# A change to a kernel

A Trainium2 kernel in raw Bass for eight cores. Each change is traced through the code before it is run; then its result is given, and at the end why.

## The inputs

From the reference program:

~~~python
kernel_name = 'mk_conv_seq_d1_conv_nchw256_4ce75c'
_drawn_inputs = setup_inputs
def setup_inputs(seed: int = 0):
    np.random.seed(seed)
    _w = jnp.asarray
    def _rec_inputs():
        import jax
        import jax.numpy as jnp
        _gk = jax.random.key(seed)
        x = -0.0002928 + 1 * jax.random.normal(jax.random.fold_in(_gk, 1), (4, 256, 64, 64), jnp.float32)
        return x
    x = _rec_inputs()
    def _L0_conv_setup():
        import jax, jax.numpy as jnp
        import numpy as np
        EPS = 1e-05
        key = jax.random.key(seed)
        ks = jax.random.split(key, 6)
        B, C, H, W = (4, 256, 64, 64)
        Cr = C // 4
        return {'x': jax.random.normal(ks[0], (B, C, H, W), dtype=jnp.float32), 'gamma': jax.random.normal(ks[1], (1,), dtype=jnp.float32), 'w1': jax.random.normal(ks[2], (Cr, C), dtype=jnp.float32) * 0.05, 'b1': jax.random.normal(ks[3], (Cr,), dtype=jnp.float32) * 0.05, 'w2': jax.random.normal(ks[4], (C, Cr), dtype=jnp.float32) * 0.05, 'b2': jax.random.normal(ks[5], (C,), dtype=jnp.float32) * 0.05}
    _L0_conv_all = _L0_conv_setup()
    _L0_conv_in = {k: v for k, v in _L0_conv_all.items() if k in ('gamma', 'w1', 'b1', 'w2', 'b2', )}
    del _L0_conv_all
    return {
        "x": x,
        "L0_conv_gamma": _L0_conv_in["gamma"],
        "L0_conv_w1": _L0_conv_in["w1"],
        "L0_conv_b1": _L0_conv_in["b1"],
        "L0_conv_w2": _L0_conv_in["w2"],
        "L0_conv_b2": _L0_conv_in["b2"],
    }
def setup_inputs(seed=0):
    import zlib
    import numpy as np
    out = dict(_drawn_inputs(seed))
    spreads = {}
    factors = {'L0_conv_w1': 3.122}
    for name, (base, spread) in spreads.items():
        noise = np.random.default_rng([zlib.crc32(name.encode()), seed]).standard_normal(out[name].shape)
        drawn = base * np.exp(spread * noise) if base else spread * noise
        out[name] = jnp.asarray(drawn.astype(out[name].dtype))
    for name, factor in factors.items():
        out[name] = (out[name] * factor).astype(out[name].dtype)
    return out
~~~

## The kernel

This version passes the check below. Parts that the changes do not touch are left out, as marked.

~~~python
import math
from collections import namedtuple
from contextlib import ExitStack
import numpy as np
import concourse.bass as bass
from concourse import mybir
F32 = mybir.dt.float32
F16 = mybir.dt.float16
I32 = mybir.dt.int32
ALU = mybir.AluOpType
ACT = mybir.ActivationFunctionType
AX = mybir.AxisListType
CORES = 8
P = 128
# ... lines 15 to 26 stand in the diff
PAIR_TILES = 2
def block_order(NB):
    QB = NB // 2
    columns = [b for i in range(QB) for b in (i, QB + i)]
    return [columns[1], columns[0]] + columns[2:]
def tile_order(NB, NT, CH, slots):
    QB, QT = NB // 2, NT // 2
    tiles, accs = [], []
    v = o = 0
# ... lines 36 to 47 stand in the diff
        v += pv
        o += other
    def turn(b):
        for k in range(CH):
            add("turn", b, None, k)
    prepared = block_order(NB)
    turn(prepared[0])
    turn(prepared[1])
    for g in range((NT - QT) // GROUP):
        for q, blk in enumerate(b for i in range(QB) for b in (i, QB + i)):
            if g == 0 and 1 <= q and q + 1 < NB:
                turn(prepared[q + 1])
            inside = [c for c in range((blk - QB) * TPB, (blk - QB + 1) * TPB) if c >= 0]
            for t in range(GROUP):
                taken = tuple((c, unit[c, g]) for c in inside if c < g * GROUP)
                later = sorted({c // PAIR_TILES for c in inside if c >= (g + 1) * GROUP})
                kept = list(zip(later, sorted(free.pop() for _ in later)))
                unit.update({(g * GROUP + t, pair): slot for pair, slot in kept})
                add("other", QT + g * GROUP + t, blk, t, blk < QB, t == 0, t == GROUP - 1, kept=tuple(kept), taken=taken)
            if blk < QB:
                accs.append(blk)
            for c in inside:
                if c < g * GROUP:
# ... lines 71 to 76 left out
    for p in range(len(pairs) + 1):
        if p < len(pairs):
            i, j = pairs[p]
            for t in range(TPB):
                add("direct", i * TPB + t, j, t, True, t == 0, t == TPB - 1, pair=p)
            accs.append(j)
        if p >= 1:
            i, j = pairs[p - 1]
# ... lines 85 to 91 stand in the diff
        accs.append(i)
    return tiles, accs
def attention_gate_kernel(nc, xt, xq, gamma, w1t, b1, w2t, b2, out):
    NB, _, _, C = xt.shape
    N = NB * BLK
    NT = N // P
    QB, QT = NB // 2, NT // 2
    NQ = N // 2
    R = w1t.shape[1]
    CH = C // P
    assert CH == 2 and NB == 8 and GROUP == 2
    KEEP_SLOTS = 32
    KEEP_COLS = PAIR_TILES * P
    tiles, accs = tile_order(NB, NT, CH, KEEP_SLOTS)
    prepared = block_order(NB)
    place = {b: idx for idx, b in enumerate(prepared)}
    TILES = len(tiles)
    by_v = [tile for tile in tiles if tile.v is not None]
    turns = [tile for tile in tiles if tile.kind == "turn"]
    others = [tile for tile in tiles if tile.o is not None]
    ends = {tile.k: tile for tile in by_v if tile.last}
    keeping = {tile.k: n for n, tile in enumerate(tile for tile in tiles if tile.kept)}
    OTHERS = len(others)
    PER_GROUP = GROUP * NB
    GROUPS = OTHERS // PER_GROUP
    OWN0 = TILES - QB * TPB
    OWN_ACC0 = len(accs) - QB
    PAIR0 = others[-1].k + 1
    PAIRS = (OWN0 - PAIR0) // (2 * TPB)
# ... lines 121 to 127 stand in the diff
        def sb(name, shape, dt):
            return ctx.enter_context(nc.sbuf_tensor(name, shape, dt))
        def sem(name):
            return ctx.enter_context(nc.semaphore(name))
        xh = sb("xh", [P, CH, N], F16)
        xl = sb("xl", [P, CH, N], F16)
        xTh = sb("xTh", [P, NT, C], F16)
        xTl = sb("xTl", [P, NT, C], F16)
        store = sb("store", [P, EXP_SLOTS, BLK], F32)
        x_in = store[:, 0:NB * TPB * C // BLK, :].rearrange("p s n -> p (s n)").rearrange("p (i t c) -> p i t c", i=NB, t=TPB)
        y = store[:, 0:QB * CH, :].rearrange("p (j k) n -> p j k n", j=QB)
        wh = store[:, QB * CH:QB * CH + N // (2 * BLK), :].rearrange("p s n -> p (s n)").bitcast(F16)
# ... lines 140 to 146 stand in the diff
        xTn = keep[:, 0:TURN_SLOTS * TPB * C // KEEP_COLS, :].rearrange("p s n -> p (s n)").rearrange(
            "p (u t c) -> p u t c", u=TURN_SLOTS, t=TPB)
        s_mem = keep[:, 0:2 * TPB * BLK // KEEP_COLS, :].rearrange("p s n -> p (s n)").rearrange(
            "p (u t n) -> p u t n", u=2, t=TPB)
        t_ring = sb("t_ring", [P, EXPONENTS, BLK], F32)
        e_ring = sb("e_ring", [P, RING, BLK], F32)
        eh_ring = sb("eh_ring", [P, RING, BLK], F16)
        el_ring = sb("el_ring", [P, RING, BLK], F16)
        s_wide = eh_ring[:].rearrange("p i (t j) -> p i t j", t=TPB)
        searched = e_ring[:, 0:TPB * C // BLK, :].rearrange("p s n -> p (s n)").rearrange("p (t c) -> p t c", t=TPB)
        identf = sb("identf", [P, P], F32)
# ... lines 158 to 164 stand in the diff
        half = sb("half", [P, NT], F32)
        r0 = sb("r0", [P, NT], F32)
        r1 = sb("r1", [P, NT], F32)
        r2 = sb("r2", [P, NT], F32)
        r3 = sb("r3", [P, NT], F32)
        rs = sb("rs", [P, NT], F32)
        offset = sb("offset", [P, 2 * TPB], F32)
        d1 = sb("d1", [P, NT], F32)
        scol = sb("scol", [P, NT], F32)
        nbias = sb("nbias", [P, NT], F32)
        vmin = sb("vmin", [P, 1], F32)
        low = sb("low", [1, 1], F32)
        flag = sb("flag", [1, 1], I32)
        smax = sb("smax", [P, NB], F32)
        srow = sb("srow", [P, NT], F32)
# ... lines 180 to 185 stand in the diff
        w_pair = sb("w_pair", [P, NT, 2], F16)
        x_row = sb("x_row", [1, CH, C], F32)
        xsum = sb("xsum", [P, CH], F32)
        osum = sb("osum", [P, CH], F32)
# ... lines 190 to 192 left out
        pool_in = sb("pool_in", [P, CH], F32)
        w1T = sb("w1T", [P, CH, R], F32)
        w2T = sb("w2T", [R, C], F32)
        b1c = sb("b1c", [R, 1], F32)
        b2c = sb("b2c", [P, CH], F32)
        nb2 = sb("nb2", [P, CH], F32)
        gam = sb("gam", [P, 1], F32)
        hid = sb("hid", [R, 1], F32)
        ez = sb("ez", [P, CH], F32)
        ez1 = sb("ez1", [P, CH], F32)
# ... lines 203 to 214 stand in the diff
        x_ld = [sem(f"x_ld{i}") for i in range(NB)]
        par_in = sem("par_in")
        consts = sem("consts")
        par_done = sem("par_done")
# ... lines 219 to 228 left out
        xsum_done = sem("xsum_done")
# ... lines 230 to 247 left out
        s_ready = sem("s_ready")
        row_exp = sem("row_exp")
        sub_done = sem("sub_done")
        copy_done = sem("copy_done")
# ... lines 252 to 265 stand in the diff
        rchain = sem("rchain")
        wh_cast = sem("wh_cast")
        wl_cast = sem("wl_cast")
        wcol_ps = sem("wcol_ps")
        wh_done = sem("wh_done")
        wp_done = sem("wp_done")
# ... lines 272 to 280 left out
        y_pool = sem("y_pool")
        gated = sem("gated")
        y_out = sem("y_out")
# ... lines 284 to 292 stand in the diff
            eng.sem_inc(passed, 1)
        def copies_by(tile):
            if tile.pair is not None:
                return len(keeping) + tile.pair * TPB + tile.t + 1
            return len(keeping) + PAIRS * TPB + tile.blk * (TPB - 1) + min(tile.t + 1, TPB - 1)
        def cols(blk):
            return slice(blk * BLK, (blk + 1) * BLK)
        @block.sync
        def _(sp):
            for i, b in enumerate(prepared):
                sp.dma_start(x_in[:, i], xt[b]).then_inc(x_ld[i], 16)
            sp.dma_start(w1T[:], w1t.rearrange("(k p) r -> p k r", p=P)).then_inc(par_in, 16)
            sp.dma_start(w2T[:], w2t).then_inc(par_in, 16)
            sp.dma_start(b1c[:], b1.rearrange("(r a) -> r a", a=1)).then_inc(par_in, 16)
# ... lines 307 to 321 left out
        @block.gpsimd
        def _(pool):
            nc.gpsimd.memset(identf[:], 0.0).then_inc(consts, 1)
# ... lines 325 to 331 stand in the diff
            def power(n):
                pool.wait_ge(ve_done, n + 1)
                s = slice(2 * n * TPB, 2 * (n + 1) * TPB)
                nc.gpsimd.tensor_tensor(r0[:, s], ve[:, s], half[:, s], ALU.pow).then_inc(pow_done, 1)
            def low_transposed(i):
                wait_apart(pool, (xTh_done, i + 1))
# ... lines 338 to 352 stand in the diff
            power(2)
            power(3)
            low_transposed(1)
# ... lines 356 to 365 stand in the diff
                nc.gpsimd.tensor_tensor(y[:, QB - 1, k, :], y[:, QB - 1, k, :], weight[:, cols(k)], ALU.add
                                        ).then_inc(y_pool, 1)
        @block.scalar
        def _(act):
            act.wait_ge(consts, 6)
            nc.scalar.copy(identh[:], identf[:]).then_inc(par_done, 1)
            def normalise(i):
                act.wait_ge(rs_done, 1)
                for t in range(TPB):
                    n = i * TPB + t
                    last = nc.scalar.activation(xTn[:, i, t, :], x_in[:, i, t, :], ACT.Identity, bias=offset[:, n:n + 1],
                                                scale=rs[:, n:n + 1])
                last.then_inc(norm_act, 1)
            def high_transposed(i):
                act.wait_ge(*normalised(i))
                n = prepared[i] * TPB
                nc.scalar.copy(xTh[:, n:n + TPB, :], xTn[:, i % TURN_SLOTS]).then_inc(xTh_done, 1)
            def high(tile):
                act.wait_ge(s_ready, tile.k + 1)
                nc.scalar.copy(xh[:, tile.t, cols(tile.row)], ps[:, tile.bank, :]).then_inc(xh_done, 1)
            def shifts(i):
                act.wait_ge(turned_ps, i + 1)
                nc.scalar.copy(shift[:, cols(i)], ps[:, ACC + i, :]).then_inc(shift_done, 1)
            for i in range(2):
                normalise(i)
            for tile in tiles[:TURNED]:
# ... lines 392 to 396 left out
            nc.scalar.mul(nb2[:], b2c[:], -1.0).then_inc(par_done, 1)
            act.wait_ge(xs_ps, 1)
            nc.scalar.copy(x_row[:], ps[0:1, SUM_BANK, :].rearrange("p (t c) -> p t c", t=CH)).then_inc(xrow_done, 1)
# ... lines 400 to 402 left out
            def keep_rows(tile):
                if tile.o == PER_GROUP:
                    act.wait_ge(xTl_done, NB)
# ... lines 406 to 412 left out
                to = keep[:, slot:slot + step * (n - 1) + 1:step, :]
                frm = ps[:, tile.bank, a:a + n * KEEP_COLS].rearrange("p (s n) -> p s n", s=n)
                nc.scalar.copy(to, frm).then_inc(copy_done, 1)
            def row_exps(tile):
                g = tile.o // PER_GROUP
                act.wait_ge(s_ready, tile.k + 1)
                if tile.v is not None:
                    act.wait_ge(sub_done, tile.v + 1)
                if tile.o >= EXP_SLOTS:
                    act.wait_ge(w_done, tile.o - EXP_SLOTS + 1)
                elif tile.o < PER_GROUP:
                    act.wait_ge(*normalised(tile.o // 2))
                if g >= 2 and tile.o % PER_GROUP == 0:
                    act.wait_ge(zrow_done, g - 1)
                n = column(tile.row)
                nc.scalar.activation(store[:, tile.o % EXP_SLOTS, :], ps[:, tile.bank, :], ACT.Exp,
                                     bias=nbias[:, n:n + 1], scale=float(2.0 ** (-2 * XS)),
                                     accum_out=z_part[:, g % 2, tile.t, tile.blk:tile.blk + 1]).then_inc(row_exp, 1)
            def keep_scores(tile):
                act.wait_ge(s_ready, tile.k + 1)
                act.wait_ge(sub_done, tile.v + 1)
                if tile.pair is not None:
                    nc.scalar.copy(s_mem[:, tile.pair % 2, tile.t, :], ps[:, tile.bank, :]).then_inc(copy_done, 1)
                elif tile.t < TPB - 1:
                    later = slice((tile.t + 1) * P, BLK)
                    nc.scalar.copy(s_mem[:, tile.blk % 2, tile.t, later], ps[:, tile.bank, later]).then_inc(copy_done, 1)
            def exps(v):
                act.wait_ge(sub_done, v + 1)
                if v >= RING:
# ... lines 442 to 449 stand in the diff
                nc.scalar.copy(wh[:, cols(j)], weight[:, cols(j)]).then_inc(wh_cast, 1)
            for tile in tiles[TURNED:]:
                if tile.kind == "turn":
                    high(tile)
                    if tile.t == CH - 1 and place[tile.row] + 1 < NB:
                        high_transposed(place[tile.row] + 1)
                if tile.kind == "direct":
                    keep_scores(tile)
                if tile.v is not None:
                    exps(tile.v)
# ... lines 460 to 476 stand in the diff
            for k in range(CH):
                nc.scalar.activation(weight[:, cols(k)], cacc[:, k, cols(QB - 1)], ACT.Copy, scale=gcw[:, k:k + 1]
                                     ).then_inc(gated, 1)
        @block.vector
        def _(dve):
# ... lines 482 to 496 left out
            def guarded(n):
                dve.wait_ge(ag_done, 2 * (n + 1))
                s = slice(2 * n * TPB, 2 * (n + 1) * TPB)
                nc.vector.tensor_scalar(ve[:, s], mv[:, s, 1], EPS, None, ALU.add).then_inc(ve_done, 1)
            def inverse_roots(i, j):
                s = slice(i * TPB, j * TPB)
                dve.wait_ge(pow_done, j // 2)
                dve.wait_ge(ve_done, j // 2)
                chained(nc.vector.tensor_tensor(r1[:, s], r0[:, s], r0[:, s], ALU.mult))
                chained(nc.vector.tensor_tensor(r2[:, s], r1[:, s], ve[:, s], ALU.mult))
                chained(nc.vector.tensor_scalar(r3[:, s], r2[:, s], -0.5 * 2 ** XS, 1.5 * 2 ** XS, ALU.mult, ALU.add))
                chained(nc.vector.tensor_tensor(rs[:, s], r3[:, s], r0[:, s], ALU.mult))
            def tokens(to, i):
                for t in range(TPB):
                    n = i * TPB + t
                    last = nc.vector.tensor_scalar(to[:, t, :], x_in[:, i, t, :], mv[:, n, 0:1], rs[:, n:n + 1],
                                                   ALU.subtract, ALU.mult)
# ... lines 514 to 520 left out
            def low_channels(tile):
                dve.wait_ge(xh_done, place[tile.row] * CH + tile.t + 1)
                nc.vector.tensor_tensor(xl[:, tile.t, cols(tile.row)], ps[:, tile.bank, :], xh[:, tile.t, cols(tile.row)],
                                        ALU.subtract).then_inc(xl_done, 1)
            dve.wait_ge(consts, 6)
# ... lines 526 to 543 left out
            nc.vector.tensor_reduce(vmin[:], mv[:, :, 1], AX.X, ALU.min).then_inc(vmin_done, 1)
            for tile in tiles[:TURNED]:
                low_channels(tile)
            dve.wait_ge(ve_done, NB // 2)
# ... lines 548 to 551 left out
            nc.vector.tensor_reduce(low[:], ps[0:1, MIN_BANK, 0:P], AX.X, ALU.min).then_inc(fchain, 1)
# ... lines 553 to 560 left out
            with dve.If_ne(search, 0):
                dve.wait_ge(dchain, count[0])
                for i in range(NB):
# ... lines 564 to 567 left out
                    nc.vector.tensor_copy(xh[:, :, cols(prepared[i])], ps[:, ACC:ACC + CH, :]).then_inc(mx_xh, 1)
                for r in range(NT):
# ... lines 570 to 575 left out
                    nc.vector.tensor_reduce(srow[:, n:n + 1], smax[:], AX.X, ALU.max).then_inc(mx_chain, 1)
# ... lines 577 to 579 left out
                nc.vector.tensor_scalar(scol[:], srow[:], 2.0 ** (-2 * XS), -ES * math.log(2.0), ALU.mult, ALU.add
                                        ).then_inc(mx_chain, 1)
                dve.wait_ge(mx_chain, NT + 2)
# ... lines 583 to 587 left out
            def sub(tile):
                dve.wait_ge(s_ready, tile.k + 1)
                if tile.o is not None and tile.o < PER_GROUP and tile.t == 0:
                    dve.wait_ge(shift_done, tile.blk + 1)
                if tile.v >= EXPONENTS:
                    dve.wait_ge(e_done, tile.v - EXPONENTS + 1)
                nc.vector.scalar_tensor_tensor(t_ring[:, tile.v % EXPONENTS, :], ps[:, tile.bank, :], float(2.0 ** (-2 * XS)),
                                               shift[:, cols(tile.blk)], ALU.mult, ALU.subtract).then_inc(sub_done, 1)
            def low_part(v):
                dve.wait_ge(e_done, v + 1)
                if v >= RING:
                    dve.wait_ge(pv_done, v - RING + 1)
                nc.vector.tensor_tensor(el_ring[:, v % RING, :], e_ring[:, v % RING, :], eh_ring[:, v % RING, :],
                                        ALU.subtract).then_inc(el_done, 1)
            def add_context(tile):
                n, bank = tile.acc, acc_bank(tile.acc)
                dve.wait_ge(pv_done, tile.v + 1)
                to = cacc[:, :, cols(tile.blk)]
                if n < QB:
                    nc.vector.tensor_copy(to, ps[:, bank:bank + CH, :]).then_inc(acc_done, 1)
                else:
                    dve.wait_ge(acc_done, n)
                    nc.vector.tensor_tensor(to, to, ps[:, bank:bank + CH, :], ALU.add).then_inc(acc_done, 1)
            def row_sums(g):
                dve.wait_ge(row_exp, (g + 1) * PER_GROUP)
                nc.vector.tensor_reduce(z_row[:, g % 2, :], z_part[:, g % 2], AX.X, ALU.add).then_inc(zrow_done, 1)
                dve.wait_ge(zrow_done, g + 1)
                nc.vector.reciprocal(rz_row[:, g % 2, :], z_row[:, g % 2, :]).then_inc(rzrow_done, 1)
                dve.wait_ge(rzrow_done, g + 1)
            def add_weight(tile):
                g = tile.o // PER_GROUP
                to = weight[:, cols(tile.blk)]
# ... lines 620 to 622 left out
                if g == 0 and tile.t == 0:
                    nc.vector.tensor_scalar(to, frm, rz_row[:, 0, 0:1], None, ALU.mult).then_inc(w_done, 1)
                else:
# ... lines 626 to 637 stand in the diff
                nc.vector.tensor_copy(rz_wide[:].rearrange("p a t j -> p (a t) j"),
                                      rz_pair[:].rearrange("p a t -> p (a t)").unsqueeze(2).broadcast_to([P, 2 * TPB, P])
                                      ).then_inc(rz_done, 1)
            def normalise_context(i):
                dve.wait_ge(zb_done, i + 1)
# ... lines 643 to 649 stand in the diff
                nc.vector.tensor_tensor(wl[:, cols(j)], weight[:, cols(j)], wh[:, cols(j)], ALU.subtract).then_inc(wl_cast, 1)
            waiting = None
            for k in range(TURNED, TILES + LAG + 2):
                tile = tiles[k] if k < TILES else None
                if tile is not None and tile.v is not None:
# ... lines 655 to 661 stand in the diff
                    low_channels(tile)
                    continue
                before = tiles[k - 2] if k < TILES else None
                if before is not None and before.kind == "turn" and before.t == CH - 1 and 2 <= place[before.row] < NB - 2:
                    normalise(place[before.row] + 2)
                w = k - PAIR0 + OTHERS if tile is None or tile.o is None else tile.o
                if 0 <= w - W_LAG < OTHERS:
# ... lines 669 to 695 stand in the diff
            nc.vector.tensor_reduce(ctot[:], csum[:], AX.X, ALU.add).then_inc(gchain, 1)
            dve.wait_ge(gchain, 3)
            nc.vector.tensor_tensor(pool_in[:], ctot[:], base[:], ALU.add).then_inc(pin_done, 1)
            dve.wait_ge(ez_done, CH)
            nc.vector.tensor_scalar(ez1[:], ez[:], 1.0, None, ALU.add).then_inc(gchain, 1)
            dve.wait_ge(gchain, 4)
            nc.vector.reciprocal(cw[:], ez1[:]).then_inc(gchain, 1)
            dve.wait_ge(gchain, 5)
            dve.wait_ge(par_in, 16 * 5)
            nc.vector.tensor_scalar(gcw[:], cw[:], gam[:], None, ALU.mult).then_inc(gchain, 1)
            dve.wait_ge(gchain, 6)
            for j in range(QB - 1):
                dve.wait_ge(y_ld[j], 16)
                for k in range(CH):
                    nc.vector.scalar_tensor_tensor(y[:, j, k, :], cacc[:, k, cols(j)], gcw[:, k:k + 1], y[:, j, k, :],
                                                   ALU.mult, ALU.add).then_inc(y_done, 1)
        @block.tensor
        def _(pe):
            def sums_x(i):
                pe.wait_ge(x_ld[i], 16)
                for t in range(0, TPB, CH):
                    last = nc.tensor.matmul(ps[0:1, SUM_BANK, :], ones[:], x_in[:, i, t:t + CH, :].rearrange("p t c -> p (t c)"),
                                            start=(i == 0 and t == 0), stop=(i == NB - 1 and t == TPB - CH))
                return last
            def turned_shifts(i):
                pe.wait_ge(wide_done, i + 1)
                for t in range(TPB):
                    last = nc.tensor.matmul(ps[:, ACC + i, t * P:(t + 1) * P], s_wide[:, i, t, :], identh[:],
                                            start=True, stop=True)
                last.then_inc(turned_ps, 1)
            def free_bank(tile):
                before = tile.before
                if before is None:
# ... lines 729 to 733 left out
                if before.kept:
                    pe.wait_ge(copy_done, keeping[before.k] + 1)
                if before.kind == "direct":
                    pe.wait_ge(copy_done, copies_by(before))
                if before.v is not None:
                    pe.wait_ge(sub_done, before.v + 1)
            def turned(tile):
                free_bank(tile)
                pe.wait_ge(*normalised(place[tile.row]))
                for t in range(TPB):
                    last = nc.tensor.transpose(ps[:, tile.bank, t * P:(t + 1) * P],
                                               xTn[:, place[tile.row] % TURN_SLOTS, t, tile.t * P:(tile.t + 1) * P], identf[:])
                last.then_inc(s_ready, 1)
            def scores(tile):
                free_bank(tile)
                if tile.o is not None and tile.o < PER_GROUP and tile.t == 0:
                    pe.wait_ge(xl_done, CH * max(2, place[tile.blk] + 1))
                m, slot = tile.row * P, tile.bank
                if tile.kind == "other":
                    kept = [keep[:, unit, :] for _, unit in tile.taken]
                    copies = sum(1 for at in keeping if at < tile.k - tile.o % PER_GROUP)
                else:
                    kept = [s_mem[:, tile.blk % 2, u, :] for u in range(tile.t if tile.pair is None else 0)]
                    copies = copies_by(tile) - (tile.t < TPB - 1)
                new = len(kept) * P
                if new < BLK:
                    n = tile.blk * BLK + new
                    for k in range(CH):
                        for a, c in ((xh, xh), (xh, xl), (xl, xh)):
                            last = nc.tensor.matmul(ps[:, slot, new:], a[:, k, m:m + P], c[:, k, n:n + BLK - new],
                                                    start=(k == 0 and a is xh and c is xh), stop=(k == CH - 1 and a is xl))
                if kept:
                    pe.wait_ge(copy_done, copies)
                for i, scored in enumerate(kept):
                    last = nc.tensor.transpose(ps[:, slot, i * P:(i + 1) * P], scored[:, tile.t * P:(tile.t + 1) * P], identf[:])
                last.then_inc(s_ready, 1)
            def flipped(tile):
                free_bank(tile)
                pe.wait_ge(copy_done, len(keeping) + (tile.pair + 1) * TPB)
                for i in range(TPB):
                    last = nc.tensor.transpose(ps[:, tile.bank, i * P:(i + 1) * P],
                                               s_mem[:, tile.pair % 2, i, tile.t * P:(tile.t + 1) * P], identf[:])
# ... lines 776 to 784 stand in the diff
                if tile.o == 2 * PER_GROUP:
                    pe.wait_ge(xTl_done, NB)
                for k in range(CH):
                    for a, c in ((xTh, eh_ring), (xTl, eh_ring), (xTh, el_ring)):
# ... lines 789 to 836 stand in the diff
            for i in range(4):
                sums_x(i)
            for tile in tiles[:TURNED]:
                turned(tile)
            for i in range(4, NB):
# ... lines 842 to 848 left out
            with pe.If_ne(search, 0):
                pe.wait_ge(xrow_done, 1)
                for i in range(NB):
# ... lines 852 to 854 left out
                    for k in range(CH):
                        for t in range(TPB):
                            last = nc.tensor.transpose(ps[:, ACC + k, t * P:(t + 1) * P], searched[:, t, k * P:(k + 1) * P],
                                                       identf[:])
                    last.then_inc(mx_turn, 1)
                pe.wait_ge(mx_xh, NB)
                for r in range(NT):
                    for u in range(2):
                        if r or u:
                            pe.wait_ge(mx_done, 2 * r + u)
                        for j in range(QB):
                            for k in range(CH):
                                last = nc.tensor.matmul(ps[:, ACC + j, :], xh[:, k, r * P:(r + 1) * P],
                                                        xh[:, k, cols(u * QB + j)], start=(k == 0), stop=(k == CH - 1))
                        last.then_inc(mx_s, 1)
            for k in range(TURNED, TILES + LAG):
                if k < TILES:
                    if tiles[k].kind == "turn":
                        turned(tiles[k])
                    elif tiles[k].kind == "flip":
                        flipped(tiles[k])
                    else:
                        scores(tiles[k])
                if k == TURNED + GROUP - 1:
                    pe.wait_ge(par_done, 1)
                    pe.wait_ge(xrow_done, 1)
# ... lines 881 to 908 stand in the diff
    import concourse.bacc as bacc
    from concourse.bass_utils import run_bass_kernel_spmd
    x = np.asarray(x)
    B, C, H, W = x.shape
    N = H * W
    NB, QB, CH = N // BLK, N // BLK // 2, C // P
# ... lines 915 to 922 left out
    for core in range(CORES):
        b, h = divmod(core, CORES // B)
        tokens = np.roll(x[b].reshape(C, N), -h * (N // 2), axis=1)
        xt = np.ascontiguousarray(tokens.reshape(C, NB, TPB, P).transpose(1, 3, 2, 0))
        xq = np.ascontiguousarray(tokens[:, :N // 2].reshape(CH, P, QB, BLK).transpose(2, 1, 0, 3))
        in_maps.append({"xt": xt, "xq": xq, **same})
    nc = bacc.Bacc("TRN2", target_bir_lowering=False, num_devices=1)
    args = [nc.dram_tensor(name, a.shape, mybir.dt.from_np(a.dtype), kind="ExternalInput").ap()
            for name, a in in_maps[0].items()]
# ... lines 932 to 934 left out
    halves = [np.asarray(r["out"]).transpose(2, 1, 0, 3).reshape(C, N // 2) for r in res]
    per = CORES // B
    return np.stack([np.concatenate(halves[b * per:(b + 1) * per], axis=1) for b in range(B)]).reshape(B, C, H, W)
~~~

## The check

Each version is built for the chip and then run in the instruction-level simulator with its race detector on. The run must end, and the outputs must be finite and agree with the reference within bounds. A version can fail by a data race, a semaphore race, a deadlock, NaN or inf, wrong values, a read of memory that it has not written, or a refusal by the build. The simulator fills memory that was never written with NaN and refuses most reads of bytes that still belong to an earlier tile.

## Change 1, to the kernel above

~~~diff
--- before.py
+++ after.py
@@ -15,12 +15,14 @@
 BLK = 512
 TPB = BLK // P
 RING = 4
+BANKS = 3
 EXPONENTS = 2
 LAG = 4
 EPS = 1e-5
 XS = 6
 ES = 13
 ZS = ES + 12
+Z_DOWN = 12
 VAR_SAFE = 1e-3
 Tile = namedtuple("Tile", "k kind row blk t v acc first last o kept taken pair bank before")
 GROUP = 2
@@ -36,12 +38,11 @@
     free = list(range(slots))
     unit = {}
     holds = {}
-    own0 = None
     def add(kind, row, blk, t, pv=False, first=False, last=False, kept=(), taken=(), pair=None):
         nonlocal v, o
         other = kind == "other"
         k = len(tiles)
-        bank = k % RING if own0 is None else (k - own0) % (RING - 1)
+        bank = k % BANKS
         tiles.append(Tile(k, kind, row, blk, t, v if pv else None, len(accs) if pv else None, first, last,
                           o if other else None, kept, taken, pair, bank, holds.get(bank)))
         holds[bank] = tiles[-1]
@@ -85,7 +86,6 @@
             for t in range(TPB):
                 add("flip", j * TPB + t, i, t, True, t == 0, t == TPB - 1, pair=p - 1)
             accs.append(i)
-    own0 = len(tiles)
     for i in range(QB):
         for t in range(TPB):
             add("direct", i * TPB + t, i, t, True, t == 0, t == TPB - 1)
@@ -121,7 +121,13 @@
     TURNED = 2 * CH
     EXP_SLOTS = PER_GROUP + 2
     W_LAG = PER_GROUP + 1
-    pool_low = [tile.v for tile in by_v if tile.o is not None and tile.o >= 2 * PER_GROUP and tile.t == GROUP - 1]
+    CAST0 = PAIR0 + W_LAG + 1
+    W_AT = CAST0 + NB + 3
+    O_AT = W_AT + 3
+    HT = NT // 2
+    by_blk = {b: [tile.v for tile in by_v if tile.blk == b] for b in range(QB)}
+    PARTS = len(by_blk[0])
+    z_col = {v: b * PARTS * TPB + n * TPB for b, vs in by_blk.items() for n, v in enumerate(vs)}
     def column(row):
         return place[row // TPB] * TPB + row % TPB
     with ExitStack() as ctx:
@@ -140,7 +146,6 @@
         wl = store[:, QB * CH + N // (2 * BLK):QB * CH + N // BLK, :].rearrange("p s n -> p (s n)").bitcast(F16)
         cacc = sb("cacc", [P, CH, NQ], F32)
         weight = sb("weight", [P, N], F32)
-        zsum = sb("zsum", [P, NQ], F32)
         shift = sb("shift", [P, NQ], F16)
         TURN_SLOTS = 3
         keep = sb("keep", [P, KEEP_SLOTS, KEEP_COLS], F32)
@@ -158,7 +163,7 @@
         identh = sb("identh", [P, P], F16)
         ones = sb("ones", [P, 1], F32)
         ones16 = sb("ones16", [P, 1], F16)
-        zones = sb("zones", [P, 1], F32)
+        zones = sb("zones", [P, 1], F16)
         stats = sb("stats", [P, NT, 6], F32)
         mv = sb("mv", [P, NT, 2], F32)
         ve = sb("ve", [P, NT], F32)
@@ -180,6 +185,7 @@
         z_part = sb("z_part", [P, 2, GROUP, NB], F32)
         z_row = sb("z_row", [P, 2, GROUP], F32)
         rz_row = sb("rz_row", [P, 2, GROUP], F32)
+        zr = sb("zr", [P, TPB], F32)
         rz = sb("rz", [P, TPB], F32)
         rz_pair = sb("rz_pair", [P, 2, TPB], F16)
         rz_wide = sb("rz_wide", [P, 2, TPB, P], F16)
@@ -203,12 +209,15 @@
         cw = sb("cw", [P, CH], F32)
         gcw = sb("gcw", [P, CH], F32)
         ps = ctx.enter_context(nc.psum_tensor("ps", [P, 8, BLK], F32))
-        ACC = RING
-        SIDE = RING - 1
+        ZB = BANKS
+        ACC = BANKS + 1
         SUM_BANK, MIN_BANK = 7, 6
-        W_COL, H_COL, Z_COL = TPB, TPB + NT, TPB + NT + 1
-        def side_bank(i):
-            return SIDE if i < QB - 1 else 1
+        O_COL = (PARTS - TPB) * TPB
+        W_COL = PARTS * TPB + O_COL
+        H_COL, Z_COL = 0, 1
+        assert PARTS * TPB * QB == BLK and 3 * CH <= TPB * TPB
+        def wide_bank(i):
+            return acc_bank(OWN_ACC0 + i) if i < QB - 1 else 0
         def acc_bank(n):
             return ACC + CH * (n % 2)
         passed = sem("passed")
@@ -252,14 +261,12 @@
         eh_done = sem("eh_done")
         e_done = sem("e_done")
         el_done = sem("el_done")
-        el_pool = sem("el_pool")
-        z_done = sem("z_done")
         pv_done = sem("pv_done")
         acc_done = sem("acc_done")
         zrow_done = sem("zrow_done")
         rzrow_done = sem("rzrow_done")
         w_done = sem("w_done")
-        zs_done = sem("zs_done")
+        z_read = sem("z_read")
         rz_done = sem("rz_done")
         zb_done = sem("zb_done")
         cn_done = sem("cn_done")
@@ -284,9 +291,8 @@
         block = ctx.enter_context(nc.Block())
         def normalised(i):
             return (norm_act, i + 1) if i < 2 else (norm_done, i - 1)
-        def low_known(v):
-            of_pool = sum(u <= v for u in pool_low)
-            return (el_pool, of_pool) if v in pool_low else (el_done, v + 1 - of_pool)
+        def w_cols(h):
+            return slice(W_COL + h * PARTS * TPB, W_COL + h * PARTS * TPB + HT)
         def wait_apart(eng, *waits):
             for s, value in waits:
                 eng.wait_ge(s, value)
@@ -325,7 +331,7 @@
             nc.gpsimd.memset(half[:], -0.5).then_inc(consts, 1)
             nc.gpsimd.memset(ones[:], 1.0).then_inc(consts, 1)
             nc.gpsimd.memset(ones16[:], 1.0).then_inc(consts, 1)
-            nc.gpsimd.memset(zones[:], float(2.0 ** -ZS)).then_inc(consts, 1)
+            nc.gpsimd.memset(zones[:], float(2.0 ** -Z_DOWN)).then_inc(consts, 1)
             pool.wait_ge(consts, 5)
             nc.gpsimd.affine_select(out=identf[:], in_=identf[:], compare_op=ALU.not_equal, fill=1.0, base=0,
                                     pattern=[[-1, P]], channel_multiplier=1).then_inc(consts, 1)
@@ -338,15 +344,6 @@
                 n = prepared[i] * TPB
                 nc.gpsimd.tensor_tensor(xTl[:, n:n + TPB, :], xTn[:, i % TURN_SLOTS], xTh[:, n:n + TPB, :], ALU.subtract
                                         ).then_inc(xTl_done, 1)
-            def low_part(v):
-                wait_apart(pool, (e_done, v + 1), (pv_done, v - RING + 1))
-                nc.gpsimd.tensor_tensor(el_ring[:, v % RING, :], e_ring[:, v % RING, :], eh_ring[:, v % RING, :],
-                                        ALU.subtract).then_inc(el_pool, 1)
-            def add_sums(tile):
-                wait_apart(pool, (e_done, tile.v + 1), (z_done, tile.v + 1))
-                to = zsum[:, cols(tile.blk)]
-                nc.gpsimd.tensor_tensor(to, to, e_ring[:, tile.v % RING, :], ALU.add).then_inc(z_done, 1)
-            nc.gpsimd.memset(zsum[:], 0.0).then_inc(z_done, 1)
             power(0)
             power(1)
             low_transposed(0)
@@ -356,10 +353,6 @@
             for tile in tiles[TURNED:]:
                 if tile.kind == "turn" and tile.t == CH - 1:
                     low_transposed(place[tile.row])
-                if tile.v in pool_low:
-                    low_part(tile.v)
-                if tile.v is not None:
-                    add_sums(tile)
             wait_apart(pool, (y_ld[QB - 1], 16))
             for k in range(CH):
                 wait_apart(pool, (gated, k + 1))
@@ -442,8 +435,7 @@
                     act.wait_ge(pv_done, v - RING + 1)
                 nc.scalar.activation(eh_ring[:, v % RING, :], t_ring[:, v % EXPONENTS, :], ACT.Exp).then_inc(eh_done, 1)
                 if v >= RING:
-                    act.wait_ge(*low_known(v - RING))
-                    act.wait_ge(z_done, v - RING + 2)
+                    act.wait_ge(el_done, v - RING + 1)
                 nc.scalar.activation(e_ring[:, v % RING, :], t_ring[:, v % EXPONENTS, :], ACT.Exp).then_inc(e_done, 1)
             def high_weight(j):
                 act.wait_ge(w_done, OTHERS)
@@ -460,17 +452,18 @@
                 if tile.kind == "other":
                     row_exps(tile)
                     keep_rows(tile)
-                if 0 <= tile.k - (OWN0 - 2 * NB) < NB:
-                    high_weight(tile.k - (OWN0 - 2 * NB))
-                if tile.k == OWN0 + 2:
+                if 0 <= tile.k - CAST0 < NB:
+                    high_weight(tile.k - CAST0)
+                if tile.k == W_AT:
                     act.wait_ge(wcol_ps, 1)
-                    nc.scalar.copy(w_pair[:, :, 0], ps[:, SIDE, W_COL:W_COL + NT]).then_inc(wh_done, 1)
+                    for h in range(2):
+                        nc.scalar.copy(w_pair[:, h * HT:(h + 1) * HT, 0], ps[:, ZB, w_cols(h)]).then_inc(wh_done, 1)
             act.wait_ge(h_ps, 1)
-            nc.scalar.activation(hid[:], ps[0:R, SIDE, H_COL:H_COL + 1], ACT.Relu, bias=b1c[:], scale=1.0 / N
+            nc.scalar.activation(hid[:], ps[0:R, ZB, H_COL:H_COL + 1], ACT.Relu, bias=b1c[:], scale=1.0 / N
                                  ).then_inc(hid_done, 1)
             act.wait_ge(z_ps, 1)
             for k in range(CH):
-                nc.scalar.activation(ez[:, k:k + 1], ps[:, SIDE, Z_COL + k:Z_COL + k + 1], ACT.Exp, bias=nb2[:, k:k + 1],
+                nc.scalar.activation(ez[:, k:k + 1], ps[:, ZB, Z_COL + k:Z_COL + k + 1], ACT.Exp, bias=nb2[:, k:k + 1],
                                      scale=-1.0).then_inc(ez_done, 1)
             act.wait_ge(gchain, 6)
             act.wait_ge(wl_cast, NB)
@@ -626,12 +619,18 @@
                     nc.vector.scalar_tensor_tensor(to, frm, rz_row[:, g % 2, tile.t:tile.t + 1], to, ALU.mult, ALU.add
                                                    ).then_inc(w_done, 1)
             def own_sums(i):
-                dve.wait_ge(zs_done, i + 1)
-                nc.vector.reciprocal(rz[:], ps[:, side_bank(i), 0:TPB]).then_inc(rchain, 1)
+                dve.wait_ge(pv_done, by_blk[i][-1] + 1)
+                n = i * PARTS * TPB
+                nc.vector.tensor_reduce(zr[:], ps[:, ZB, n:n + PARTS * TPB].rearrange("p (x b) -> p b x", b=TPB), AX.X, ALU.add
+                                        ).then_inc(z_read, 1)
+                dve.wait_ge(z_read, i + 1)
+                nc.vector.reciprocal(rz[:], zr[:]).then_inc(rchain, 1)
                 dve.wait_ge(rchain, 3 * i + 1)
-                nc.vector.tensor_copy(rz_pair[:, 0, :], rz[:]).then_inc(rchain, 1)
+                up = float(2.0 ** (ZS - Z_DOWN))
+                nc.vector.tensor_scalar(rz_pair[:, 0, :], rz[:], up, None, ALU.mult).then_inc(rchain, 1)
                 dve.wait_ge(rchain, 3 * i + 2)
-                nc.vector.tensor_tensor(rz_pair[:, 1, :], rz[:], rz_pair[:, 0, :], ALU.subtract).then_inc(rchain, 1)
+                nc.vector.scalar_tensor_tensor(rz_pair[:, 1, :], rz[:], up, rz_pair[:, 0, :], ALU.mult, ALU.subtract
+                                               ).then_inc(rchain, 1)
                 dve.wait_ge(rchain, 3 * i + 3)
                 if i:
                     dve.wait_ge(zb_done, i)
@@ -643,7 +642,7 @@
                 dve.wait_ge(acc_done, OWN_ACC0 + i + 1)
                 for k in range(CH):
                     to = cacc[:, k, cols(i)]
-                    nc.vector.scalar_tensor_tensor(to, to, float(2.0 ** -(XS + ZS)), ps[:, side_bank(i), :], ALU.mult, ALU.mult,
+                    nc.vector.scalar_tensor_tensor(to, to, float(2.0 ** -(XS + ZS)), ps[:, wide_bank(i), :], ALU.mult, ALU.mult,
                                                    accum_out=csum[:, k, i:i + 1]).then_inc(cn_done, 1)
             def low_weight(j):
                 dve.wait_ge(wh_cast, j + 1)
@@ -655,7 +654,9 @@
                     sub(tile)
                 if waiting is not None:
                     low_part(waiting)
-                waiting = tile.v if tile is not None and tile.v not in pool_low else None
+                waiting = tile.v if tile is not None else None
+                if k - LAG - 1 == TILES - 1:
+                    own_sums(QB - 1)
                 if k - LAG - 1 in ends:
                     add_context(ends[k - LAG - 1])
                 if tile is not None and tile.kind == "turn":
@@ -669,27 +670,26 @@
                     add_weight(others[w - W_LAG])
                 if w % PER_GROUP == 0 and 1 <= w // PER_GROUP <= GROUPS:
                     row_sums(w // PER_GROUP - 1)
-                if 0 <= k - 1 - (OWN0 - 2 * NB) < NB:
-                    low_weight(k - 1 - (OWN0 - 2 * NB))
-                if k == OWN0 + 3:
-                    dve.wait_ge(wh_done, 1)
-                    nc.vector.tensor_tensor(w_pair[:, :, 1], ps[:, SIDE, W_COL:W_COL + NT], w_pair[:, :, 0], ALU.subtract
-                                            ).then_inc(wp_done, 1)
-                if k == OWN0 + TPB + 1:
+                if 0 <= k - 1 - CAST0 < NB:
+                    low_weight(k - 1 - CAST0)
+                if k == W_AT + 1:
+                    dve.wait_ge(wh_done, 2)
+                    for h in range(2):
+                        nc.vector.tensor_tensor(w_pair[:, h * HT:(h + 1) * HT, 1], ps[:, ZB, w_cols(h)],
+                                                w_pair[:, h * HT:(h + 1) * HT, 0], ALU.subtract).then_inc(wp_done, 1)
+                if k == O_AT + 1:
                     dve.wait_ge(o_ps, 1)
-                    nc.vector.tensor_reduce(osum[:], ps[:, SIDE, 0:2 * CH].rearrange("p (k a) -> p k a", k=CH),
+                    nc.vector.tensor_reduce(osum[:], ps[:, ZB, O_COL:O_COL + 2 * CH].rearrange("p (k a) -> p k a", k=CH),
                                             AX.X, ALU.add).then_inc(gchain, 1)
-                    nc.vector.tensor_copy(xsum[:], ps[:, SIDE, 2 * CH:3 * CH]).then_inc(xsum_done, 1)
+                    nc.vector.tensor_copy(xsum[:], ps[:, ZB, O_COL + 2 * CH:O_COL + 3 * CH]).then_inc(xsum_done, 1)
                     dve.wait_ge(gchain, 1)
                     dve.wait_ge(xsum_done, 1)
                     nc.vector.scalar_tensor_tensor(base[:], osum[:], float(2.0 ** -XS), xsum[:], ALU.mult, ALU.add
                                                    ).then_inc(gchain, 1)
                 after = k - LAG - OWN0
-                if after > TPB and after % TPB == 1 and after // TPB <= QB - 1:
+                if after >= TPB and after % TPB == 0 and after // TPB <= QB - 1:
                     own_sums(after // TPB - 1)
-                if after == QB * TPB - 1:
-                    own_sums(QB - 1)
-                if after > TPB and after % TPB == 3 and after // TPB <= QB - 1:
+                if after >= TPB and after % TPB == 2 and after // TPB <= QB - 1:
                     normalise_context(after // TPB - 1)
             normalise_context(QB - 1)
             dve.wait_ge(cn_done, QB * CH)
@@ -776,9 +776,11 @@
                 last.then_inc(s_ready, 1)
             def context(tile):
                 bank = acc_bank(tile.acc)
-                pe.wait_ge(*low_known(tile.v))
+                pe.wait_ge(el_done, tile.v + 1)
                 if tile.first and tile.acc >= 2:
                     pe.wait_ge(acc_done, tile.acc - 1)
+                if tile.first and tile.acc >= OWN_ACC0 + 2:
+                    pe.wait_ge(cn_done, CH * (tile.acc - OWN_ACC0 - 1))
                 if tile.v == 0:
                     pe.wait_ge(xTl_done, 1)
                     pe.wait_ge(shift_done, QB)
@@ -789,48 +791,51 @@
                         last = nc.tensor.matmul(ps[:, bank + k, :], a[:, tile.row, k * P:(k + 1) * P], c[:, tile.v % RING, :],
                                                 start=(tile.first and a is xTh and c is eh_ring),
                                                 stop=(tile.last and c is el_ring))
-                last.then_inc(pv_done, 1)
-            def gather_sums(i):
-                pe.wait_ge(z_done, by_v[-1].v + 2 - (QB - 1 - i) * TPB)
-                if i == QB - 1:
-                    pe.wait_ge(sub_done, by_v[-1].v)
-                    pe.wait_ge(copy_done, copies_by(by_v[-1]))
-                elif i:
-                    pe.wait_ge(cn_done, CH * i)
-                else:
+                if tile.k >= W_AT - LAG:
+                    pe.wait_ge(wp_done, 2)
+                if tile.k >= O_AT - LAG:
                     pe.wait_ge(gchain, 1)
                     pe.wait_ge(xsum_done, 1)
-                for t in range(TPB):
-                    last = nc.tensor.matmul(ps[:, side_bank(i), t:t + 1], zsum[:, i * BLK + t * P:i * BLK + (t + 1) * P], zones[:],
-                                            start=True, stop=True)
-                last.then_inc(zs_done, 1)
+                if tile.k >= OWN0 + TPB:
+                    pe.wait_ge(z_read, tile.blk)
+                for b in range(TPB):
+                    at = z_col[tile.v] + b
+                    for c in (eh_ring, el_ring):
+                        last = nc.tensor.matmul(ps[:, ZB, at:at + 1], c[:, tile.v % RING, b * P:(b + 1) * P], zones[:],
+                                                start=(c is eh_ring), stop=(c is el_ring))
+                last.then_inc(pv_done, 1)
             def spread_sums(i):
                 pe.wait_ge(rz_done, i + 1)
+                if i < QB - 1:
+                    pe.wait_ge(acc_done, OWN_ACC0 + i + 1)
+                else:
+                    pe.wait_ge(sub_done, by_v[-1].v + 1)
+                    pe.wait_ge(copy_done, copies_by(by_v[-1]))
                 for t in range(TPB):
                     for a in range(2):
-                        last = nc.tensor.matmul(ps[:, side_bank(i), t * P:(t + 1) * P], rz_wide[:, a, t, :], identh[:],
+                        last = nc.tensor.matmul(ps[:, wide_bank(i), t * P:(t + 1) * P], rz_wide[:, a, t, :], identh[:],
                                                 start=(a == 0), stop=(a == 1))
                 last.then_inc(zb_done, 1)
             def weight_columns():
                 pe.wait_ge(wl_cast, NB)
-                pe.wait_ge(sub_done, tiles[OWN0 - 1].v + 1)
                 for t in range(NT):
+                    at = w_cols(t // HT).start + t % HT
                     for w in (wh, wl):
-                        last = nc.tensor.matmul(ps[:, SIDE, W_COL + t:W_COL + t + 1], w[:, t * P:(t + 1) * P], ones16[:],
+                        last = nc.tensor.matmul(ps[:, ZB, at:at + 1], w[:, t * P:(t + 1) * P], ones16[:],
                                                 start=(w is wh), stop=(w is wl))
                 last.then_inc(wcol_ps, 1)
             def other_sums():
-                pe.wait_ge(wp_done, 1)
+                pe.wait_ge(wp_done, 2)
                 for k in range(CH):
-                    o = 2 * k
+                    o = O_COL + 2 * k
                     for t in range(NT):
-                        nc.tensor.matmul(ps[:, SIDE, o:o + 2], xTh[:, t, k * P:(k + 1) * P], w_pair[:, t, :],
+                        nc.tensor.matmul(ps[:, ZB, o:o + 2], xTh[:, t, k * P:(k + 1) * P], w_pair[:, t, :],
                                          start=(t == 0), stop=False)
-                        last = nc.tensor.matmul(ps[:, SIDE, o:o + 1], xTl[:, t, k * P:(k + 1) * P], w_pair[:, t, 0:1],
+                        last = nc.tensor.matmul(ps[:, ZB, o:o + 1], xTl[:, t, k * P:(k + 1) * P], w_pair[:, t, 0:1],
                                                 start=False, stop=(t == NT - 1))
                 for k in range(CH):
                     for t in range(CH):
-                        last = nc.tensor.matmul(ps[:, SIDE, 2 * CH + k:2 * CH + k + 1], x_row[0:1, t, k * P:(k + 1) * P],
+                        last = nc.tensor.matmul(ps[:, ZB, O_COL + 2 * CH + k:O_COL + 2 * CH + k + 1], x_row[0:1, t, k * P:(k + 1) * P],
                                                 ones[0:1, :], start=(t == 0), stop=(t == CH - 1))
                 last.then_inc(o_ps, 1)
             pe.wait_ge(consts, 6)
@@ -881,28 +886,24 @@
                     for i in range(QB):
                         turned_shifts(i)
                 after = k - LAG - OWN0
-                if k - LAG == TILES - 1:
-                    gather_sums(QB - 1)
+                if k == W_AT:
+                    weight_columns()
+                if k == O_AT:
+                    other_sums()
                 done = tiles[k - LAG]
                 if done.v is not None:
                     context(done)
-                if k == OWN0 + 1:
-                    weight_columns()
-                if k == OWN0 + TPB:
-                    other_sums()
-                if after >= TPB and after % TPB == 0:
-                    gather_sums(after // TPB - 1)
-                if after >= TPB and after % TPB == 2:
+                if after >= TPB and after % TPB == 1:
                     spread_sums(after // TPB - 1)
             spread_sums(QB - 1)
             pe.wait_ge(pin_done, 1)
             for k in range(CH):
-                last = nc.tensor.matmul(ps[0:R, SIDE, H_COL:H_COL + 1], w1T[:, k, :], pool_in[:, k:k + 1],
+                last = nc.tensor.matmul(ps[0:R, ZB, H_COL:H_COL + 1], w1T[:, k, :], pool_in[:, k:k + 1],
                                         start=(k == 0), stop=(k == CH - 1))
             last.then_inc(h_ps, 1)
             pe.wait_ge(hid_done, 1)
             for k in range(CH):
-                last = nc.tensor.matmul(ps[:, SIDE, Z_COL + k:Z_COL + k + 1], w2T[:, k * P:(k + 1) * P], hid[:],
+                last = nc.tensor.matmul(ps[:, ZB, Z_COL + k:Z_COL + k + 1], w2T[:, k * P:(k + 1) * P], hid[:],
                                         start=True, stop=True)
             last.then_inc(z_ps, 1)
 def kernel(x, L0_conv_gamma, L0_conv_w1, L0_conv_b1, L0_conv_w2, L0_conv_b2):
~~~

### Trace

1. The diff, hunk by hunk.
 - Constants: `BANKS = 3` and `Z_DOWN = 12` are added.
 - `tile_order`: the bank becomes `k % BANKS` and `own0` goes.
 - Schedule: `pool_low` goes; `CAST0`, `W_AT`, `O_AT`, `HT`, `by_blk`, `PARTS` and `z_col` come.
 - SBUF: `zsum` goes, `zones` becomes F16, `zr` [P, 4] is added.
 - PSUM: `ZB` is bank 3, `ACC` stays at 4; `side_bank` becomes `wide_bank`; `O_COL`, `W_COL`, `H_COL` and `Z_COL` are columns of `ZB`.
 - Semaphores: `el_pool`, `z_done` and `zs_done` go, `z_read` comes; `low_known` becomes `w_cols`.
 - gpsimd: the memset of `zones` changes value; `low_part`, `add_sums` and the `zsum` memset go.
 - scalar: `exps` waits on `el_done`; the casts move to `CAST0`, the `w_pair` copy to `W_AT` in two halves.
 - vector: `own_sums` reduces `ZB`; the `w_pair` low half runs at `W_AT + 1`, `osum`/`xsum` at `O_AT + 1`; the lags change.
 - tensor: `context` gains waits and the column sums of `eh_ring`/`el_ring`; `gather_sums` goes; `weight_columns` and `other_sums` move; the tail uses `ZB`.

2. Numbers. NB = 8, QB = 4, TPB = 4, CH = 2, NT = 32, GROUP = 2. Turn tiles: 8 × 2 = 16. Others: 8 groups × 16 = 128, of which 8 × 4 × 2 = 64 carry a `v`. So `PAIR0` = 144, and from there every tile is "direct" or "flip" and carries a `v`, giving v = k − 80. `W_LAG` = 17, `CAST0` = 162, `W_AT` = 173, `O_AT` = 176, `LAG` = `RING` = 4. With 6 pairs, `OWN0` = 192 and `TILES` = 208. A block has 16 + 12 + 4 = 32 v tiles, so `PARTS` = 32 and 32 × 4 × 4 = 512, which the new assert accepts.

3. Columns of `ZB`. `z_col` is 128·b + 4·n. `O_COL` = 28 × 4 = 112 and `W_COL` = 240, so `w_cols` are 240:256 and 368:384. Those columns belong to the own tiles of blocks 1 and 2; columns 112:118 belong to the own tiles of block 0. Could a sum be overwritten? Own tiles start at k = 192, and the temporary uses are meant for 173 to 177, before them. No column overlap in time by design.

4. Flags in `ZB`. Could `start` on one column destroy another's partial sum? The Trainium skill's PSUM page says a starting matmul clears bits across the bank and not data, and a group whose bits are cleared midway overwrites. In `context`, each column's `eh_ring` start is followed directly by its `el_ring` stop, so no other group opens between them. In `other_sums`, each k finishes its chain before the next starts. Values survive.

5. `zones` in F16 holds 2^-12, a normal half value, and both operands of the new matmul are F16. `own_sums` multiplies by 2^(25−12), restoring the former scale. In the removed Pool code, `el_done` now counts every v because `waiting = tile.v`, so `el_done` ≥ v + 1 is the right count.

6. Three score banks. `turned(tiles[3])` takes bank 0, last held by tile 0. The release waits are partly in left-out lines, so the early release is not settled here. For later v tiles, `pe.wait_ge(sub_done, before.v + 1)` orders the reuse behind DVE's `sub`. The low halves of tiles 0 to 3 do not visibly need anything PE issues after `turned(3)`.

7. The new waits in `context`. Question: can PE obey `if tile.k >= W_AT - LAG: pe.wait_ge(wp_done, 2)`? `W_AT - LAG` = 169. PE's trip k = 173 runs `scores(tiles[173])`, then `weight_columns()`, then `context(tiles[169])`, v = 89. The context matmuls issue, then PE blocks until `wp_done` is 2. Only after that come the `ZB` column sums, whose last matmul carries `pv_done`. PE therefore stands in trip 173, with tile 174 not scored and `pv_done` at 89.

8. Who raises `wp_done`? Only DVE, under `if k == W_AT + 1`, that is k = 174. That trip starts with `sub(tile)` for tile 174, whose first line is `dve.wait_ge(s_ready, tile.k + 1)`, a wait for 175. Each tile adds one to `s_ready`; after `scores(tiles[173])` the count is 174. The 175th comes from `scores(tiles[174])`, in PE's trip 174, behind the blocked wait. PE waits for DVE and DVE for PE.

9. Might DVE's increments come earlier by another path? The two `tensor_tensor` instructions that increment `wp_done` are printed only in that branch, and `sub(tile)` stands at the head of the same trip. One queue runs its waits in program order, so nothing overtakes.

10. A second cycle through ACT. The DVE branch also needs `wh_done` 2, raised by ACT under `if tile.k == W_AT`. In that trip ACT first runs `exps(93)`, with `act.wait_ge(pv_done, v - RING + 1)`, a wait for 90. The 90th `pv_done` is v = 89, tile 169: exactly the context held in step 7. So ACT never reaches its `w_pair` copy, even if DVE could pass `sub(174)`.

11. Is the arrangement sensitive to the exact v numbering? No. Tiles 169 to 174 all carry consecutive `v`, and `RING` equals `LAG`, so the ACT cycle holds by construction; the `s_ready` cycle depends only on k.

12. Is `weight_columns` itself reachable? It needs `wl_cast` 8. ACT casts at k = 162 to 169, DVE's `low_weight` runs at 163 to 170. DVE's trip 170 needs only `sub(170)` and earlier work, which PE has issued. So `wcol_ps` can fire, and the stop is met right after it. The former code put its weight columns at `OWN0 + 1` with no `wp_done` wait inside `context`.

13. The same pattern repeats at `O_AT`: `context` of tile 172 waits on `gchain` 1, raised by DVE in trip 177 behind `sub(177)`, while PE is in trip 176. It is never reached.

14. Weighing. The cycle of steps 7 and 8 is certain on every schedule, and that of step 10 closes independently. Nothing printed fails earlier: columns, flags, dtypes and counts hold up to trip 173. The forecast is that PE, ACT and DVE stop with `wp_done` at 0, and the run does not end.

Verdict before the run: it deadlocks (chance of passing: 3 in 100).

### Result

The version deadlocked.

~~~text
DeadlockException: Deadlock detected!
simulate(): machine quiescent with 44 timeline(s) still parked — deadlock:
  core 0 I-1265: parked on SemWait { wait: SyncWait { sync_type: semaphore, id: 148, ant_name: Some("pv_done"), wait_mode: sem_ge_imm, wait_value: Some(90), wait_reg: None }, receive_overhead_ns: 8 }
  core 0 I-139: parked on SemWait { wait: SyncWait { sync_type: semaphore, id: 176, ant_name: Some("gated"), wait_mode: sem_ge_imm, wait_value: Some(1), wait_reg: None }, receive_overhead_ns: 8 }
  core 0 I-2976: parked on SemWait { wait: SyncWait { sync_type: semaphore, id: 141, ant_name: Some("s_ready"), wait_mode: sem_ge_imm, wait_value: Some(175), wait_reg: None }, receive_overhead_ns: 11 }
  core 0 I-6770: parked on SemWait { wait: SyncWait { sync_type: semaphore, id: 162, ant_name: Some("wp_done"), wait_mode: sem_ge_imm, wait_value: Some(2), wait_reg: None }, receive_overhead_ns: 29 }
[cut]
~~~

## Trying a fix

Steps 7, 8 and 10 found it: PE is parked on `wp_done` 2 in `context(tiles[169])`, DVE on `s_ready` 175, ACT on `pv_done` 90; Pool's `gated` 1 only follows. The message is cut. Step 13's `O_AT` twin is mended too; both waits must begin one tile later.

~~~diff
--- before.py
+++ after.py
@@ -792,7 +792,7 @@
                                                 start=(tile.first and a is xTh and c is eh_ring),
                                                 stop=(tile.last and c is el_ring))
-                if tile.k >= W_AT - LAG:
+                if tile.k > W_AT - LAG:
                     pe.wait_ge(wp_done, 2)
-                if tile.k >= O_AT - LAG:
+                if tile.k > O_AT - LAG:
                     pe.wait_ge(gchain, 1)
                     pe.wait_ge(xsum_done, 1)
@@ -887,11 +887,11 @@
                         turned_shifts(i)
                 after = k - LAG - OWN0
+                done = tiles[k - LAG]
+                if done.v is not None:
+                    context(done)
                 if k == W_AT:
                     weight_columns()
                 if k == O_AT:
                     other_sums()
-                done = tiles[k - LAG]
-                if done.v is not None:
-                    context(done)
                 if after >= TPB and after % TPB == 1:
                     spread_sums(after // TPB - 1)
~~~

Tile 169's context now gives `pv_done` 90 before `weight_columns()`, and `scores(tiles[174])` gives `s_ready` 175 before PE waits on `wp_done`. Trips 176 and 177 follow the same order for `gchain`. PE still stays out of `ZB` while ACT and DVE read it. The new `z_read` and `cn_done` waits of the tail also resolve when counted. The remaining risk is a race or wrong value in the tail that the deadlock hid. Chance of passing: 84 in 100.

The patched version passed the check.

The run confirms a cure for the simulated check; the version was not run on a chip. No run tested `>` apart from the reordering, or either pair alone. By the printed waits the reordering is not needed, since `pv_done` 90 in ACT's `exps(93)` and `pv_done` 93 in DVE's `low_part(96)` already hold the `ZB` reads behind tiles 169 and 172. "both waits must begin one tile later" is too strong: moving the readers ahead of those waits is another place. No part of the change is given up, only an early issue of the column work.

## Why change 1 failed

The code's ordered waits decide the case: a count that releases an engine must not depend on work which that engine issues after its wait. A chip would hang too: the skill's hang page lists unsatisfiable waits. Before change 1, `context` had no such wait and wrote no side bank. `other_sums()` waited on the low halves only at `OWN0 + TPB`, one trip after DVE's branch at `OWN0 + 3`.

The trace in hindsight. The forecast was right, by the right cause: steps 7 and 8 decided it, and the message bears out step 10's second cycle. One false step: 10, "ACT first runs `exps(93)`". Tile 173 is the second tile of the direct run 172 to 175, so `keep_scores` comes first; its waits, `s_ready` 174 and `sub_done` 94, are met. The numbers 162, 173, 176, 192 and 208 recount correctly.

Step 6 rested on left-out release lines; the stop at trip 173 shows that the early banks let the run through. PE parked on `wp_done` confirms step 12. Step 13's second cycle never showed in a run; the patched version lacks it, since `> O_AT - LAG` starts at tile 173, after `flipped(tiles[177])`.

To carry over. When a wait is added inside a lagged stage of a software pipeline spread over engines, write down the trip in which each engine raises and meets it, and check that the raiser's earlier waits in that trip need nothing the waiter issues later.
